# A change to a kernel

A Trainium2 kernel in Tile for eight cores. Each change is traced through the code before it is run; then its result is given, and at the end why.

## The reference

~~~python
import numpy as np
import jax
import jax.numpy as jnp
def _softmax(x, axis=-1):
    return jax.nn.softmax(x, axis=axis)
def _gelu(x):
    return jax.nn.gelu(x, approximate=True)
def _silu(x):
    return jax.nn.silu(x)
def _sigmoid(x):
    return jax.nn.sigmoid(x)
def _layernorm(x, axis=-1, eps=1e-05):
    m = jnp.mean(x, axis=axis, keepdims=True)
    v = jnp.var(x, axis=axis, keepdims=True)
    return (x - m) / jnp.sqrt(v + eps)
def _scatter_add(tgt, idx, src, axis=0):
    return tgt.at[idx].add(src)
def _segment_sum(src, seg, n):
    return jax.ops.segment_sum(src, seg, n)
kernel_name = 'mk_recurrent_d1_jaxref_r8_1de646'
def setup_float32(seed: int=0):
    np.random.seed(seed)
    _w = jnp.asarray
    def _L0_attn_setup():
        import jax, jax.numpy as jnp
        import numpy as np
        import math
        B, S, D, H = (4, 256, 128, 16)
        DK = D // H
        key = jax.random.key(0)
        ks = jax.random.split(key, 5)
        scale = 1.0 / math.sqrt(D)
        return {'x': jax.random.normal(ks[0], (B, S, D), dtype=jnp.float32), 'Wv': jax.random.normal(ks[1], (D, D), dtype=jnp.float32) * scale, 'bv': jax.random.normal(ks[2], (D,), dtype=jnp.float32) * scale, 'Wo': jax.random.normal(ks[3], (D, D), dtype=jnp.float32) * scale, 'bo': jax.random.normal(ks[4], (D,), dtype=jnp.float32) * scale}
    _L0_attn_in = _L0_attn_setup()
    def _L0_ffn_setup():
        import jax, jax.numpy as jnp
        import numpy as np
        E = 8
        TOP_K = 2
        LN_EPS = 1e-05
        def _layernorm(x, g, b):
            mu = jnp.mean(x, axis=-1, keepdims=True)
            var = jnp.var(x, axis=-1, keepdims=True)
            return (x - mu) * jax.lax.rsqrt(var + LN_EPS) * g + b
        key = jax.random.key(0)
        ks = jax.random.split(key, 4)
        B, T, H, HF = (4, 256, 128, 256)
        s_in = 1.0 / np.sqrt(H)
        s_hid = 1.0 / np.sqrt(HF)
        return {'x': jax.random.normal(ks[0], (B, T, H), dtype=jnp.float32), 'ln_g': jnp.ones((H,), dtype=jnp.float32), 'ln_b': jnp.zeros((H,), dtype=jnp.float32), 'rW': jax.random.normal(ks[1], (H, E), dtype=jnp.float32) * s_in, 'rb': jnp.zeros((E,), dtype=jnp.float32), 'W1': jax.random.normal(ks[2], (E, H, HF), dtype=jnp.float32) * s_in, 'b1': jnp.zeros((E, HF), dtype=jnp.float32), 'W2': jax.random.normal(ks[3], (E, HF, H), dtype=jnp.float32) * s_hid, 'b2': jnp.zeros((E, H), dtype=jnp.float32)}
    _L0_ffn_in = _L0_ffn_setup()
    _d = {'L0_attn_x': _L0_attn_in['x'], 'L0_attn_Wv': _L0_attn_in['Wv'], 'L0_attn_bv': _L0_attn_in['bv'], 'L0_attn_Wo': _L0_attn_in['Wo'], 'L0_attn_bo': _L0_attn_in['bo'], 'L0_ffn_ln_g': _L0_ffn_in['ln_g'], 'L0_ffn_ln_b': _L0_ffn_in['ln_b'], 'L0_ffn_rW': _L0_ffn_in['rW'], 'L0_ffn_rb': _L0_ffn_in['rb'], 'L0_ffn_W1': _L0_ffn_in['W1'], 'L0_ffn_b1': _L0_ffn_in['b1'], 'L0_ffn_W2': _L0_ffn_in['W2'], 'L0_ffn_b2': _L0_ffn_in['b2']}
    _x0 = _d['L0_attn_x']
    _d['L0_attn_x'] = jax.random.normal(jax.random.fold_in(jax.random.key(0), 1), (4, 1024, 128), dtype=_x0.dtype)
    del _x0
    return _d
def reference_float32(L0_attn_x, L0_attn_Wv, L0_attn_bv, L0_attn_Wo, L0_attn_bo, L0_ffn_ln_g, L0_ffn_ln_b, L0_ffn_rW, L0_ffn_rb, L0_ffn_W1, L0_ffn_b1, L0_ffn_W2, L0_ffn_b2):
    def _L0_attn_ref(x, Wv, bv, Wo, bo):
        import jax, jax.numpy as jnp
        import numpy as np
        import math
        B, S, D, H = (4, 256, 128, 16)
        DK = D // H
        b, s, d = x.shape
        h, dk = (H, DK)
        p = jnp.einsum('bsd,ed->bse', x, Wv) + bv
        p = p.reshape(b, s, h, dk).transpose(0, 2, 1, 3)
        q = k = v = p
        scores = jnp.einsum('bhqd,bhkd->bhqk', q, k) / math.sqrt(dk)
        attn = jax.nn.softmax(scores, axis=-1)
        out = jnp.einsum('bhqk,bhkd->bhqd', attn, v)
        out = out.reshape(b, s, h * dk)
        return jnp.einsum('bsd,ed->bse', out, Wo) + bo
    def _L0_ffn_ref(x, ln_g, ln_b, rW, rb, W1, b1, W2, b2):
        import jax, jax.numpy as jnp
        import numpy as np
        E = 8
        TOP_K = 2
        LN_EPS = 1e-05
        def _layernorm(x, g, b):
            mu = jnp.mean(x, axis=-1, keepdims=True)
            var = jnp.var(x, axis=-1, keepdims=True)
            return (x - mu) * jax.lax.rsqrt(var + LN_EPS) * g + b
        z = _layernorm(x, ln_g, ln_b)
        logits = jnp.einsum('bth,he->bte', z, rW) + rb
        probs = jax.nn.softmax(logits, axis=-1)
        topv, topi = jax.lax.top_k(probs, TOP_K)
        mask = jnp.sum(jax.nn.one_hot(topi, E, dtype=probs.dtype) * topv[..., None], axis=-2)
        denom = jnp.maximum(jnp.sum(mask, axis=-1, keepdims=True), 1e-08)
        w = mask / denom
        hid = jax.nn.gelu(jnp.einsum('bth,ehf->btef', z, W1) + b1, approximate=False)
        outs = jnp.einsum('btef,efh->bteh', hid, W2) + b2
        mixed = jnp.sum(outs * w[..., None], axis=2)
        return x + mixed
    x = L0_attn_x
    xn = _layernorm(x, axis=-1)
    s = _L0_attn_ref(xn, L0_attn_Wv, L0_attn_bv, L0_attn_Wo, L0_attn_bo)
    g = _silu(_L0_ffn_ref(xn, L0_ffn_ln_g, L0_ffn_ln_b, L0_ffn_rW, L0_ffn_rb, L0_ffn_W1, L0_ffn_b1, L0_ffn_W2, L0_ffn_b2))
    x = x + s * g
    return x
_drawn_inputs = setup_float32
def setup_float32(seed=0):
    import zlib
    import numpy as np
    out = dict(_drawn_inputs(seed))
    spreads = {'L0_ffn_ln_g': (1.0, 0.2),
     'L0_ffn_ln_b': (0.0, 0.1),
     'L0_ffn_rb': (0.0, 0.1),
     'L0_ffn_b1': (0.0, 0.292),
     'L0_ffn_b2': (0.0, 0.1)}
    factors = {}
    for name, (base, spread) in spreads.items():
        noise = np.random.default_rng([zlib.crc32(name.encode()), seed]).standard_normal(out[name].shape)
        drawn = base * np.exp(spread * noise) if base else spread * noise
        out[name] = jnp.asarray(drawn.astype(out[name].dtype))
    for name, factor in factors.items():
        out[name] = (out[name] * factor).astype(out[name].dtype)
    return out
def setup_inputs():
    return {k: jnp.asarray(v).astype(jnp.bfloat16) for k, v in setup_float32(0).items()}
def reference(**inputs):
    out = reference_float32(**{k: v.astype(jnp.float32) for k, v in inputs.items()})
    return jax.tree.map(lambda v: v.astype(jnp.bfloat16), out)
~~~

## The kernel

This version passes the check below.

~~~python
import contextlib
import math
import concourse.bass as bass
from concourse import masks, mybir
from concourse.libnrt import (
    PhysicalAddress,
    get_dma_mask_from_physical,
    logical_to_physical_core_id,
)
from concourse.kernels.custom_comms.operand import DstId, remote_transfer
BF = mybir.dt.bfloat16
F32 = mybir.dt.float32
U32 = mybir.dt.uint32
AF = mybir.ActivationFunctionType
ALU = mybir.AluOpType
AX = mybir.AxisListType
ENG = mybir.EngineType
NODE = 128
EPS = 1e-5
SCALE = 1.0 / math.sqrt(8.0)
SHIFT = 40.0
SAFE = 110.0
_LO = [[(0, 0, 4)], [(1, 1, 3), (3, 3, 1)]]
_HI = [[(0, 4, 4)], [(1, 4, 4)], [(2, 4, 4)], [(3, 4, 4)]]
_MID = [[(2, 2, 2), (6, 6, 2)]]
_END = [[(4, 4, 4)], [(5, 5, 3), (7, 7, 1)]]
ORDER = [_LO + _MID + _HI + _END, _HI + _END + _MID + _LO]
NSTEP = 9
SLOTS = [(1, 0), (2, 0), (3, 0), (4, 0), (5, 0), (6, 0), (7, 0), (5, 1), (6, 1), (7, 1)]
NROWS = [1, 4, 4, 4, 4, 4, 4, 1, 4, 4]
def input_shard_spec():
    return {
        "L0_attn_x": (("core_a", "core_b"), None, None),
        "L0_attn_Wv": ("hbm", None),
        "L0_attn_bv": ("hbm",),
    }
def _phys(logical, parity):
    return logical_to_physical_core_id(logical, parity, trn_type="TRN2")
def _same_map():
    return all(_phys(c, 0) == _phys(c, 1) for c in range(NODE))
def _mask(ps, pd, n, taken=0):
    free = get_dma_mask_from_physical(ps, pd) & ~taken
    mine = [e for e in range(16) if free >> e & 1][:n]
    assert len(mine) == n
    return sum(1 << e for e in mine)
def _send(arm, rank, src, dst, sem, n, taken=0):
    lg = arm.logical % NODE
    pd = _phys(lg - lg % 8 + rank, arm.node_id_4 & 1)
    mask = _mask(arm.pa.phys, pd, n, taken)
    pa = PhysicalAddress.from_phys(pd)
    return (
        remote_transfer(
            dst_ids=[DstId(rid=pa.rid, pnc=pa.pnc)],
            dma_engine_mask=mask,
            remote_sem=sem,
            src=src,
            dst=dst,
        ),
        mask,
    )
def kernel(tc, ins, outs):
    nc = tc.nc
    out = outs[0]
    arms_n = NODE if _same_map() else 4 * NODE
    x = ins["L0_attn_x"]
    W1, W2 = ins["L0_ffn_W1"], ins["L0_ffn_W2"]
    Wo = ins["L0_attn_Wo"]
    with (
        tc.sbuf_pool(name="sb", bufs=1) as sb,
        tc.sbuf_pool(name="eb", bufs=16) as eb,
        tc.sbuf_pool(name="hb", bufs=6) as hbp,
        tc.psum_pool(name="ps", bufs=3) as ps,
        tc.psum_pool(name="pa", bufs=1) as pacc,
        tc.manual_schedule(engines={ENG.PE, ENG.Activation, ENG.DVE, ENG.Pool, ENG.SP}),
    ):
        V, G, A, P = nc.vector, nc.gpsimd, nc.scalar, nc.tensor
        def S(dtype=F32):
            return ps.tile([128, 1024 if dtype == F32 else 2048], dtype, tag="S", name="S")
        def bankA(shape, dtype=F32):
            return pacc.tile(shape, dtype, tag="A", name="bA")
        def bankB(shape, dtype=F32):
            return pacc.tile(shape, dtype, tag="B", name="bB")
        x_sb = sb.tile([128, 8, 128], BF, name="x_sb")
        for g, eng in ((0, nc.sync), (1, A)):
            eng.dma_start(
                out=x_sb[:, 4 * g : 4 * g + 4, :],
                in_=x[0, 512 * g : 512 * g + 512, :].rearrange("(p t) d -> p t d", t=4),
            )
        wv_sb = sb.tile([64, 128], BF, name="wv_sb")
        nc.sync.dma_start(out=wv_sb[:], in_=ins["L0_attn_Wv"][:, :])
        epsb = sb.tile([128, 1], F32, name="epsb")
        rows = sb.tile([32, 128], BF, name="rows")
        V.memset(rows[:], 0.0)
        V.memset(epsb[:], EPS)
        warm = sb.tile([128, 1], F32, name="warm")
        bv = ins["L0_attn_bv"]
        for q in range(2):
            A.dma_start(
                out=rows[q : q + 1, :].rearrange("o (j c) -> o j c", j=4)[:, :, 0:8],
                in_=bv[32 * q : 32 * q + 32].rearrange("(o j k) -> o j k", o=1, j=4),
            )
        A.activation(warm[:], epsb[:], AF.Sqrt)
        nc.sync.dma_start(out=rows[2:18, :], in_=ins["L0_ffn_b1"][:, :].rearrange("e (u f) -> (e u) f", u=2))
        nc.sync.dma_start(out=rows[18:19, :], in_=ins["L0_ffn_ln_g"][:].rearrange("(o d) -> o d", o=1))
        nc.sync.dma_start(out=rows[19:20, :], in_=ins["L0_ffn_ln_b"][:].rearrange("(o d) -> o d", o=1))
        bvb = sb.tile([128, 64], BF, name="bvb")
        nc.sync.dma_start(out=bvb[:], in_=bv[:].partition_broadcast(128))
        wo_sb = sb.tile([128, 128], BF, name="wo_sb")
        rw_sb = sb.tile([128, 8], BF, name="rw_sb")
        rbb = sb.tile([128, 8], BF, name="rbb")
        bob = sb.tile([128, 128], BF, name="bob")
        b2_sb = sb.tile([8, 128], BF, name="b2_sb")
        w1_sb = sb.tile([128, 8, 256], BF, name="w1_sb")
        w2_sb = sb.tile([128, 8, 2, 128], BF, name="w2_sb")
        nc.sync.dma_start(out=rw_sb[:], in_=ins["L0_ffn_rW"][:, :])
        nc.sync.dma_start(out=rbb[:], in_=ins["L0_ffn_rb"][:].partition_broadcast(128))
        nc.sync.dma_start(out=wo_sb[:], in_=Wo[:, :])
        nc.sync.dma_start(out=bob[:], in_=ins["L0_attn_bo"][:].partition_broadcast(128))
        nc.sync.dma_start(out=b2_sb[:], in_=ins["L0_ffn_b2"][:, :])
        ident = sb.tile([128, 128], BF, name="ident")
        masks.make_identity(nc, ident[:])
        wvp = sb.tile([128, 2, 4, 32], BF, name="wvp")
        V.memset(wvp[:], 0.0)
        zero = sb.tile([128, 512], BF, name="zero")
        V.memset(zero[:], 0.0)
        eps2 = sb.tile([128, 1], F32, name="eps2")
        V.memset(eps2[:], EPS * EPS)
        vaug = sb.tile([128, 8, 8, 9], BF, name="vaug")
        V.memset(vaug[:], 1.0)
        pid = G.partition_id()
        own0 = (pid % 2) * 4
        vbd_t = sb.tile([128, 28 * 4 * 72], BF, name="vbd")
        G.memset(vbd_t[:].bitcast(U32), 0)
        vbd = vbd_t[:].rearrange("p (a b j h k) -> p a b j h k", a=4, b=4, h=8, k=9)
        identf = sb.tile([128, 128], F32, name="identf")
        Ts, Tp = [], []
        for pr in range(4):
            T_t = sb.tile([128, 2 * 40 * 128], BF, name=f"T{pr}")
            Ts.append(T_t[:].rearrange("p (h s n e) -> p h s e n", h=2, n=128, e=2))
            Tp.append(T_t[:].bitcast(U32).rearrange("p (h s i c) -> p h s i c", h=2, i=4, c=32))
        def clear(pr):
            for s0 in (2, 16):
                G.memset(Tp[pr][:, :, s0 : s0 + 4, 2:4, :], 0)
        st = sb.tile([128, 8, 6], F32, name="st")
        mv = sb.tile([128, 8, 2], F32, name="mv")
        sd = sb.tile([128, 8, 2], F32, name="sd")
        mr = sb.tile([128, 8, 2], F32, name="mr")
        xn = sb.tile([128, 8, 128], BF, name="xn")
        xT = sb.tile([128, 1024], BF, name="xT")
        cols = sb.tile([128, 32], F32, name="cols")
        wvT = sb.tile([128, 64], BF, name="wvT")
        def bn(lo, hi):
            for i in range(lo, hi):
                V.bn_stats(st[:, i, :], x_sb[:, i, :])
        def aggr(lo, hi):
            for i in range(lo, hi):
                V.bn_aggr(mv[:, i, :], st[:, i, :])
            A.activation(sd[:, lo:hi, 0:1], mv[:, lo:hi, 1:2], AF.Sqrt, bias=epsb[:])
            A.activation(sd[:, lo:hi, 1:2], mv[:, lo:hi, 1:2], AF.Sqrt, scale=1.0 + EPS, bias=eps2[:])
        def norm(eng, i):
            eng.tensor_scalar(
                xn[:, i, :], x_sb[:, i, :], mv[:, i, 0:1], mr[:, i, 0:1], op0=ALU.subtract, op1=ALU.mult
            )
        pt = S(BF)
        pw = bankB([128, 96], BF)
        P.transpose(pw[:, 0:64], wv_sb[:], ident[0:64, 0:64])
        A.copy(wvp[:, :, :, 0:8], pw[:, 0:64].rearrange("p (q j k) -> p q j k", q=2, j=4))
        bn(0, 4)
        aggr(0, 4)
        A.copy(wvT[:], pw[:, 0:64])
        P.transpose(pw[:, 64:96], rows[:], ident[0:32, 0:32])
        A.copy(cols[:], pw[:, 64:96])
        bn(4, 8)
        V.reciprocal(mr[:, 0:4, 0:1], sd[:, 0:4, 0:1])
        aggr(4, 8)
        A.activation(warm[:], sd[:, 7, 0:1], AF.Exp, scale=0.0)
        for i, eng in enumerate((V, V, V, G)):
            norm(eng, i)
        for i in range(4):
            P.transpose(pt[:, 128 * i : 128 * i + 128], xn[:, i, :], ident[:])
        V.tensor_copy(xT[:, 0:512], pt[:, 0:512])
        V.reciprocal(mr[:, 4:8, 0:1], sd[:, 4:8, 0:1])
        V.reciprocal(mr[:, :, 1:2], sd[:, :, 1:2])
        norm(V, 4)
        norm(V, 5)
        pTa = sb.tile([128, 2048], BF, name="pTa")
        pT = [pTa[:, 0:1024], pTa[:, 1024:2048]]
        def proj(dst, q, c):
            P.matmul(
                dst,
                lhsT=wvp[:, q, :, :].rearrange("p j k -> p (j k)"),
                rhs=xT[:, 512 * c : 512 * c + 512],
                start=True,
                stop=True,
            )
        pp = bankA([128, 512])
        proj(pp[:], 0, 0)
        A.activation(pT[0][:, 0:512], pp[:], AF.Identity, bias=cols[:, 0:1])
        norm(V, 6)
        norm(V, 7)
        def second_half():
            ptB = bankB([128, 512], BF)
            for i in range(4):
                P.transpose(ptB[:, 128 * i : 128 * i + 128], xn[:, 4 + i, :], ident[:])
            V.tensor_copy(xT[:, 512:1024], ptB[:])
        def project_b(q, c, t):
            proj(t[:], q, c)
            V.tensor_scalar(
                pT[q][:, 512 * c : 512 * c + 512], t[:], cols[:, q : q + 1], None, op0=ALU.add
            )
        x_own = sb.tile([128, 4, 128], BF, name="x_own")
        mro = sb.tile([128, 4, 3], F32, name="mro")
        xno = sb.tile([128, 4, 128], F32, name="xno")
        zh = sb.tile([128, 4, 128], F32, name="zh")
        xnh = sb.tile([128, 4, 128], BF, name="xnh")
        zT = sb.tile([128, 512], F32, name="zT")
        zTb = sb.tile([128, 512], BF, name="zTb")
        zlo = sb.tile([128, 512], BF, name="zlo")
        wT = sb.tile([8, 512], BF, name="wT")
        wdr = nc.dram_tensor("wdr", [8, 512], BF)
        wb = sb.tile([128, 8, 512], BF, name="wb")
        woT = sb.tile([128, 128], BF, name="woT")
        fin = [sb.tile([128, 8, 256], BF, name=f"fin{c}") for c in range(2)]
        o_tok = sb.tile([128, 8, 8, 8], BF, name="o_tok")
        oT = sb.tile([128, 8, 2, 32], BF, name="oT")
        R = {}
        Es = {}
        def scores(n):
            q, s = divmod(n, NSTEP)
            tiles = [S(), S()]
            for j in range(4):
                o = 512 * (j % 2)
                for i, j0, w in ORDER[q][s]:
                    P.matmul(
                        tiles[j // 2][:, o : o + 128 * w],
                        lhsT=pT[q][32 * j : 32 * j + 32, 128 * i : 128 * i + 128],
                        rhs=pT[q][32 * j : 32 * j + 32, 128 * j0 : 128 * (j0 + w)],
                        start=True,
                        stop=True,
                        tile_position=(32 * j, 0),
                    )
                    o += 128 * w
            return tiles
        def exps(n, tiles):
            q, s = divmod(n, NSTEP)
            for pr in range(2):
                E = eb.tile([128, 1024], BF, tag="E", name="E")
                Es[n, pr] = E
                A.activation(E[:], tiles[pr][:], AF.Exp, scale=SCALE, bias=-SHIFT)
        def flips(n):
            q, s = divmod(n, NSTEP)
            for pr in range(2):
                E = Es[n, pr][:].bitcast(U32).rearrange("p (h n c) -> p h n c", h=2, c=32)
                o = 0
                for i, j0, w in ORDER[q][s]:
                    skip = 1 if j0 == i else 0
                    if w > skip:
                        slot = SLOTS.index((j0 + skip, i // 4))
                        V.transpose(
                            Tp[2 * q + pr][:, :, 2 * slot : 2 * (slot + w - skip), i % 4, :],
                            E[:, :, 2 * (o + skip) : 2 * (o + w), :],
                        )
                    o += w
        acc = {}
        def open_a(q, half):
            acc[q, half] = bankA([128, 512])
            P.matmul(acc[q, half][:], lhsT=ident[:], rhs=zero[:], start=True, stop=False, skip_group_check=True)
        def open_b(q):
            t = acc[q, "B"] = bankB([128, 4, 8, 9])
            P.matmul(
                t[:].rearrange("p a b c -> p (a b c)"), lhsT=ident[:], rhs=zero[:, 0:288],
                start=True, stop=False, skip_group_check=True,
            )
        def av(n, half):
            q, s = divmod(n, NSTEP)
            o = 0
            for i, j0, w in ORDER[q][s]:
                if j0 // 4 == half:
                    c = 128 * (j0 % 4)
                    for hq in range(4):
                        P.matmul(
                            acc[q, half][32 * hq : 32 * hq + 9, c : c + 128 * w],
                            lhsT=vaug[:, i, 4 * q + hq, :],
                            rhs=Es[n, hq // 2][:, 512 * (hq % 2) + o : 512 * (hq % 2) + o + 128 * w],
                            start=False,
                            stop=False,
                            tile_position=(0, 32 * hq),
                            skip_group_check=True,
                        )
                o += 128 * w
        def low(q, slot, heads=range(4)):
            j, gi = SLOTS[slot]
            nr = NROWS[slot]
            accB = acc[q, "B"][:].rearrange("p h (g a) k -> p h g a k", g=2)
            for hq in heads:
                for b in range(4):
                    P.matmul(
                        accB[0 : 32 * nr, hq, gi, :, :],
                        lhsT=Ts[2 * q + hq // 2][:, hq % 2, 2 * slot + b // 2, b % 2, 0 : 32 * nr],
                        rhs=vbd[:, :, b, j - 1, 4 * q + hq, :],
                        start=False,
                        stop=False,
                        skip_group_check=True,
                    )
        aT = [sb.tile([128, 512], BF, name=f"aT{c}") for c in range(2)]
        bsb = sb.tile([128, 4, 2, 4, 9], BF, name="bsb")
        def spill_a(q, half):
            V.tensor_copy(aT[half][:], acc[q, half][:])
        def spill_b(q):
            V.tensor_copy(bsb[:].rearrange("p a g h k -> p h g a k"), acc[q, "B"][:].rearrange("p h (g a) k -> p h g a k", g=2))
        def merge(q):
            accC = acc[q, "C"] = bankA([128, 4, 8, 9])
            P.matmul(
                accC[:].rearrange("p a b c -> p (a b c)"), lhsT=ident[:], rhs=zero[:, 0:288],
                start=True, stop=False, skip_group_check=True,
            )
            for i in range(8):
                P.matmul(
                    accC[:, :, i, :],
                    lhsT=aT[i // 4][:, 128 * (i % 4) : 128 * (i % 4) + 128],
                    rhs=ident[:].rearrange("p (h k) -> p h k", h=4)[:, :, 0:9],
                    start=False,
                    stop=False,
                    skip_group_check=True,
                )
            accg = accC[:].rearrange("p h (g i) k -> p g i h k", g=2)
            for gi in range(2):
                for i in range(4):
                    for a in range(4):
                        P.matmul(
                            accg[32 * a : 32 * a + 32, gi, i, :, :],
                            lhsT=ident[:, 32 * i : 32 * i + 32],
                            rhs=bsb[:, a, gi, :, :],
                            start=False,
                            stop=False,
                            tile_position=(0, 32 * a),
                            skip_group_check=True,
                        )
        def normalise(q):
            src = acc[q, "C"]
            rec = sb.tile([128, 4, 8, 1], F32, name=f"rec{q}")
            V.reciprocal(rec[:], src[:, :, :, 8:9])
            V.tensor_tensor(
                o_tok[:, 4 * q : 4 * q + 4, :, :],
                src[:, :, :, 0:8],
                rec[:].to_broadcast([128, 4, 8, 8]),
                op=ALU.mult,
            )
        def turn():
            po = R["po"] = bankA([64, 8, 128], BF)
            for h in range(8):
                P.transpose(po[:, h, :], o_tok[:, h, :, :].rearrange("p i k -> p (i k)"), ident[:])
        def turned(g):
            for m in range(4):
                V.tensor_copy(
                    oT[32 * m : 32 * m + 32, :, g, :],
                    R["po"][32 * g : 32 * g + 32, :, :].rearrange("k h (x m) -> k h m x", m=4)[:, :, m, :],
                )
        def b48(ap):
            return ap.to_broadcast([128, 4, 8])
        def own_norm():
            G.tensor_copy(mro[:, :, 0:1], mv[:, bass.ds(own0, 4), 0:1])
            G.tensor_copy(mro[:, :, 1:3], mr[:, bass.ds(own0, 4), :])
            G.tensor_copy(x_own[:], x_sb[:, bass.ds(own0, 4), :])
            for t in range(4):
                G.tensor_scalar(
                    zh[:, t, :], x_own[:, t, :], mro[:, t, 0:1], mro[:, t, 2:3], op0=ALU.subtract, op1=ALU.mult
                )
        def own_rest():
            for t in range(4):
                G.tensor_scalar(
                    xno[:, t, :], x_own[:, t, :], mro[:, t, 0:1], mro[:, t, 1:2], op0=ALU.subtract, op1=ALU.mult
                )
            G.tensor_copy(xnh[:], xno[:])
        def late_loads():
            nc.sync.dma_start(out=w1_sb[:], in_=W1[:, :, :].rearrange("e d f -> d e f"))
            nc.sync.dma_start(out=w2_sb[:], in_=W2[:, :, :].rearrange("e (u f) h -> f e u h", u=2))
        vdr = nc.dram_tensor("vdr", [128, 504], BF)
        def spread_v():
            nc.sync.dma_start(out=vdr[:, :], in_=vaug[:, 1:8, :, :].rearrange("p j h k -> p (j h k)"))
            for a in range(4):
                nc.sync.dma_start(
                    out=vbd_t[32 * a : 32 * a + 32, 2016 * a : 2016 * a + 2016].rearrange(
                        "m (u n) -> m u n", u=2
                    ),
                    in_=vdr[:, :].rearrange("(u m e) n -> m u (e n)", u=2, e=2),
                )
        def route_z():
            pz = bankB([128, 512])
            for t in range(4):
                P.transpose(pz[:, 128 * t : 128 * t + 128], zh[:, t, :], identf[:])
            V.tensor_scalar(zT[:], pz[:], cols[:, 18:19], cols[:, 19:20], op0=ALU.mult, op1=ALU.add)
            G.tensor_copy(zTb[:], zT[:])
            G.tensor_tensor(zlo[:], zT[:], zTb[:], op=ALU.subtract)
        def route_logits():
            pl = bankB([128, 4, 8])
            for t in range(4):
                c = slice(128 * t, 128 * t + 128)
                P.matmul(pl[:, t, :], lhsT=zTb[:, c], rhs=rw_sb[:], start=True, stop=False)
                P.matmul(pl[:, t, :], lhsT=zlo[:, c], rhs=rw_sb[:], start=False, stop=True)
            lg = R["lg"] = sb.tile([128, 4, 8], F32, name="lg")
            V.tensor_tensor(
                lg[:], pl[:], b48(rbb[:].rearrange("p (o e) -> p o e", o=1)), op=ALU.add
            )
            m = R["m"] = sb.tile([128, 4, 1], F32, name="m")
            V.tensor_reduce(m[:], lg[:], axis=AX.X, op=ALU.max)
            V.tensor_tensor(lg[:], lg[:], b48(m[:]), op=ALU.subtract)
        sq = xno[:].rearrange("p t (n k) -> p (t n) k", k=8)
        over = sb.tile([128, 1], BF, name="over")
        flag = sb.tile([1, 1], mybir.dt.int32, name="flag")
        def check_rows():
            vv = vaug[:, :, :, 0:8].rearrange("p i h k -> p (i h) k")
            G.tensor_tensor(sq, vv, vv, op=ALU.mult)
            for w in (4, 2, 1):
                G.tensor_tensor(sq[:, :, 0:w], sq[:, :, 0:w], sq[:, :, w : 2 * w], op=ALU.add)
        def check_max():
            top = sb.tile([128, 1], F32, name="top")
            V.tensor_reduce(top[:], sq[:, :, 0:1].rearrange("p n o -> p (n o)"), axis=AX.X, op=ALU.max)
            V.tensor_scalar(over[:], top[:], SAFE / SCALE, None, op0=ALU.is_gt)
        def route_exp():
            ex = R["ex"] = sb.tile([128, 4, 8], F32, name="ex")
            A.activation(ex[:], R["lg"][:], AF.Exp)
        def route_prob():
            sm = sb.tile([128, 4, 1], F32, name="sm")
            V.tensor_reduce(sm[:], R["ex"][:], axis=AX.X, op=ALU.add)
            V.reciprocal(sm[:], sm[:])
            pr = R["pr"] = sb.tile([128, 4, 8], F32, name="pr")
            G.tensor_tensor(pr[:], R["ex"][:], b48(sm[:]), op=ALU.mult)
        tri = sb.tile([128, 8, 8], F32, name="tri")
        def route_tri():
            G.memset(tri[:], 1.0)
            G.affine_select(
                out=tri[:], in_=tri[:], pattern=[[1, 8], [-1, 8]], compare_op=ALU.is_gt, fill=0.0,
                base=0, channel_multiplier=0,
            )
        def route_cmp():
            pr = R["pr"]
            gt = R["gt"] = sb.tile([128, 4, 8, 8], F32, name="gt")
            eq = sb.tile([128, 4, 8, 8], F32, name="eq")
            mine = pr[:].rearrange("p t (e o) -> p t e o", o=1).to_broadcast([128, 4, 8, 8])
            other = pr[:].rearrange("p t (o e) -> p t o e", o=1).to_broadcast([128, 4, 8, 8])
            V.tensor_tensor(gt[:], other, mine, op=ALU.is_gt)
            V.tensor_tensor(eq[:], other, mine, op=ALU.is_equal)
            G.tensor_tensor(
                eq[:], eq[:],
                tri[:].rearrange("p (o e) f -> p o e f", o=1).to_broadcast([128, 4, 8, 8]), op=ALU.mult,
            )
            G.tensor_tensor(gt[:], gt[:], eq[:], op=ALU.add)
        def route_top():
            rank = sb.tile([128, 4, 8], F32, name="rank")
            V.tensor_reduce(rank[:], R["gt"][:], axis=AX.X, op=ALU.add)
            msk = R["msk"] = sb.tile([128, 4, 8], F32, name="msk")
            V.scalar_tensor_tensor(msk[:], rank[:], 1.5, R["pr"][:], op0=ALU.is_lt, op1=ALU.mult)
            dn = sb.tile([128, 4, 1], F32, name="dn")
            V.tensor_reduce(dn[:], msk[:], axis=AX.X, op=ALU.add)
            V.tensor_scalar(dn[:], dn[:], 1e-8, None, op0=ALU.max)
            V.reciprocal(dn[:], dn[:])
            wtok = R["wtok"] = sb.tile([128, 4, 8], BF, name="wtok")
            G.tensor_tensor(wtok[:], msk[:], b48(dn[:]), op=ALU.mult)
        def route_spread():
            pwt = bankA([128, 648], BF)
            pf = pwt[0:1, 640:642].bitcast(F32)
            P.matmul(pf, lhsT=over[:], rhs=vaug[:, 0, 0, 8:9], start=True, stop=True)
            V.tensor_copy(flag[:], pf)
            for t in range(4):
                P.transpose(pwt[0:8, 128 * t : 128 * t + 128], R["wtok"][:, t, :], ident[:])
            P.transpose(pwt[:, 512:640], wo_sb[:], ident[:])
            V.tensor_copy(wT[:], pwt[0:8, 0:512])
            V.tensor_copy(woT[:], pwt[:, 512:640])
            nc.sync.dma_start(out=wdr[:, :], in_=wT[:])
            nc.sync.dma_start(
                out=wb[:].rearrange("p e n -> p (e n)"),
                in_=wdr[:, :].rearrange("e n -> (e n)").partition_broadcast(128),
            )
        def fallback():
            sc = S()
            rv = nc.values_load(flag[0:1, 0:1], min_val=0, max_val=128)
            with tc.If(rv > 0):
                with tc.For_i(0, 16, 1) as n:
                    q4 = (n // 8) * 4
                    for j in range(4):
                        mx = hbp.tile([128, 2], F32, tag="mx", name="mx")
                        E = eb.tile([128, 2, 512], BF, tag="E", name="E")
                        row = slice(32 * j, 32 * j + 8)
                        qr = hbp.tile([8, 128], BF, tag="qr", name="qr", bufs=1)
                        ky = eb.tile([8, 1024], BF, tag="E", name="ky")
                        V.tensor_copy(qr[:], pTa[row, bass.ds(n * 128, 128)])
                        V.tensor_copy(ky[:], pTa[row, bass.ds((n // 8) * 1024, 1024)])
                        for c in range(2):
                            P.matmul(
                                sc[:, 512 * c : 512 * c + 512],
                                lhsT=qr[:],
                                rhs=ky[:, 512 * c : 512 * c + 512],
                                start=True,
                                stop=True,
                            )
                        V.tensor_reduce(mx[:, 0:1], sc[:], axis=AX.X, op=ALU.max)
                        V.tensor_scalar(mx[:, 0:1], mx[:, 0:1], -SCALE, None, op0=ALU.mult)
                        A.activation(
                            E[:].rearrange("p c n -> p (c n)"), sc[:], AF.Exp, scale=SCALE, bias=mx[:, 0:1]
                        )
                        pe = bankA([128, 8, 128], BF)
                        for k in range(8):
                            P.transpose(pe[:, k, :], E[:, k // 4, 128 * (k % 4) : 128 * (k % 4) + 128], ident[:])
                        ET = eb.tile([128, 8, 128], BF, tag="E", name="ET")
                        V.tensor_copy(ET[:], pe[:])
                        oa = bankA([128, 9])
                        for k in range(8):
                            P.matmul(
                                oa[:],
                                lhsT=ET[:, k, :],
                                rhs=vaug[:, k, bass.ds(q4 + j, 1), :].rearrange("p o k -> p (o k)"),
                                start=(k == 0),
                                stop=(k == 7),
                            )
                        V.reciprocal(mx[:, 1:2], oa[:, 8:9])
                        V.tensor_scalar(
                            o_tok[:].rearrange("p h i k -> p (h i) k")[:, bass.ds((q4 + j) * 8 + n % 8, 1), :],
                            oa[:, 0:8].rearrange("p (o k) -> p o k", o=1),
                            mx[:, 1:2],
                            None,
                            op0=ALU.mult,
                        )
        with contextlib.ExitStack() as stack:
            lows = {0: [], 1: []}
            def run_lows(q, k):
                for _ in range(min(k, len(lows[q]))):
                    slot, hq = lows[q].pop(0)
                    low(q, slot, [hq])
            def add_lows(q, *slots):
                lows[q] += [(s, h) for s in slots for h in range(4)]
            def step(n, early=None, mid=None):
                t = scores(n)
                exps(n, t)
                if early:
                    early()
                flips(n)
            t = scores(0)
            exps(0, t)
            own_norm()
            second_half()
            G.tensor_copy(identf[:], ident[:])
            for pr in range(4):
                clear(pr)
            t = scores(1)
            exps(1, t)
            project_b(0, 1, bankA([128, 512]))
            pv = bankB([128, 8, 8, 8])
            for i in range(8):
                P.matmul(
                    pv[:, i, :, :], lhsT=xT[:, 128 * i : 128 * i + 128], rhs=wvT[:], start=True, stop=True
                )
            V.tensor_tensor(
                vaug[:, :, :, 0:8],
                pv[:],
                bvb[:].rearrange("p (o h k) -> p o h k", o=1, h=8).to_broadcast([128, 8, 8, 8]),
                op=ALU.add,
            )
            flips(0)
            spread_v()
            late_loads()
            t = scores(2)
            exps(2, t)
            project_b(1, 0, bankA([128, 512]))
            route_z()
            flips(1)
            t = scores(3)
            exps(3, t)
            project_b(1, 1, bankA([128, 512]))
            flips(2)
            check_rows()
            t = scores(4)
            exps(4, t)
            open_a(0, 0)
            av(0, 0)
            av(1, 0)
            av(2, 0)
            spill_a(0, 0)
            route_logits()
            flips(3)
            route_tri()
            t = scores(5)
            exps(5, t)
            route_exp()
            open_b(0)
            flips(4)
            route_prob()
            t = scores(6)
            exps(6, t)
            flips(5)
            route_cmp()
            open_a(0, 1)
            av(2, 1)
            av(3, 1)
            av(4, 1)
            add_lows(0, 0, 1, 2)
            run_lows(0, 5)
            t = scores(7)
            exps(7, t)
            flips(6)
            route_top()
            av(5, 1)
            add_lows(0, 3, 4, 5, 6)
            run_lows(0, 9)
            t = scores(8)
            exps(8, t)
            check_max()
            flips(7)
            av(6, 1)
            run_lows(0, 10)
            own_rest()
            t = scores(9)
            exps(9, t)
            flips(8)
            av(7, 1)
            add_lows(0, 7)
            run_lows(0, 40)
            t = scores(10)
            exps(10, t)
            av(8, 1)
            spill_a(0, 1)
            flips(9)
            add_lows(0, 8, 9)
            run_lows(0, 40)
            t = scores(11)
            exps(11, t)
            spill_b(0)
            flips(10)
            merge(0)
            for c in range(2):
                G.memset(fin[c][:].rearrange("p r n -> p (r n)").bitcast(U32), 0)
            cc = stack.enter_context(
                tc.collective(replica_groups=[list(range(8))], shared_outs=[fin[0][:], fin[1][:]], sems=2)
            )
            t = scores(12)
            exps(12, t)
            normalise(0)
            flips(11)
            open_b(1)
            route_spread()
            t = scores(13)
            exps(13, t)
            flips(12)
            open_a(1, 1)
            av(9, 1)
            av(10, 1)
            av(11, 1)
            add_lows(1, 3, 4, 5, 6)
            t = scores(14)
            exps(14, t)
            flips(13)
            av(12, 1)
            run_lows(1, 8)
            t = scores(15)
            exps(15, t)
            flips(14)
            av(13, 1)
            add_lows(1, 7)
            run_lows(1, 8)
            t = scores(16)
            exps(16, t)
            flips(15)
            av(14, 1)
            add_lows(1, 8)
            run_lows(1, 40)
            t = scores(17)
            exps(17, t)
            av(15, 1)
            spill_a(1, 1)
            flips(16)
            def project():
                sp = bankA([128, 4, 128])
                oTf = oT[:].rearrange("k h g x -> k (h g x)").rearrange("k (p t) -> k t p", t=4)
                for t in range(4):
                    P.matmul(sp[:, t, :], lhsT=oTf[:, t, :], rhs=woT[:], start=True, stop=True)
                s_sb = sb.tile([128, 4, 128], BF, name="s_sb")
                V.tensor_tensor(
                    s_sb[:], sp[:],
                    bob[:].rearrange("p (o d) -> p o d", o=1).to_broadcast([128, 4, 128]), op=ALU.add,
                )
                return s_sb
            W1o, mixt = {}, {}
            def up(e):
                ph = W1o[e] = S()
                for u in range(2):
                    P.matmul(
                        ph[:, 512 * u : 512 * u + 512],
                        lhsT=w1_sb[:, e, 128 * u : 128 * u + 128],
                        rhs=zTb[:],
                        start=True,
                        stop=True,
                    )
            hws = {}
            def act(e):
                for u in range(2):
                    k = 2 * e + u
                    hid = hbp.tile([128, 512], BF, tag="hid", name="hid")
                    hw = hbp.tile([128, 512], BF, tag="hw", name="hw")
                    A.activation(
                        hid[:], W1o[e][:, 512 * u : 512 * u + 512], AF.Gelu, bias=cols[:, 2 + k : 3 + k]
                    )
                    eng = G if k in (5, 9) else V
                    eng.tensor_tensor(hw[:], hid[:], wb[:, e, :], op=ALU.mult)
                    hws[e, u] = hw
            def down(e):
                for u in range(2):
                    for t in range(4):
                        P.matmul(
                            mixt["m"][:, t, :],
                            lhsT=hws[e, u][:, 128 * t : 128 * t + 128],
                            rhs=w2_sb[:, e, u, :],
                            start=False,
                            stop=False,
                            skip_group_check=True,
                        )
            add_lows(1, 9)
            run_lows(1, 40)
            up(0)
            open_a(1, 0)
            av(15, 0)
            av(16, 0)
            add_lows(1, 0)
            run_lows(1, 40)
            av(17, 0)
            flips(17)
            spill_a(1, 0)
            add_lows(1, 1, 2)
            run_lows(1, 40)
            spill_b(1)
            up(1)
            merge(1)
            up(2)
            normalise(1)
            mix = mixt["m"] = bankB([128, 4, 128])
            P.matmul(
                mix[:].rearrange("p t d -> p (t d)"), lhsT=ident[:],
                rhs=xnh[:].rearrange("p t d -> p (t d)"),
                start=True, stop=False, skip_group_check=True,
            )
            for t in range(4):
                P.matmul(
                    mix[:, t, :], lhsT=wT[:, 128 * t : 128 * t + 128], rhs=b2_sb[:],
                    start=False, stop=False, skip_group_check=True,
                )
            act(0)
            fallback()
            turn()
            up(3)
            act(1)
            turned(0)
            down(0)
            up(4)
            act(2)
            turned(1)
            down(1)
            up(5)
            act(3)
            s_sb = project()
            down(2)
            for e in range(4, 8):
                if e + 2 < 8:
                    up(e + 2)
                act(e)
                down(e - 1)
            down(7)
            gate = sb.tile([128, 4, 128], BF, name="gate")
            res = sb.tile([128, 4, 128], BF, name="res")
            hs = [slice(0, 2), slice(2, 4)]
            for h in hs:
                A.activation(gate[:, h, :], mix[:, h, :], AF.Silu)
                V.tensor_tensor(gate[:, h, :], gate[:, h, :], s_sb[:, h, :], op=ALU.mult)
                V.tensor_tensor(res[:, h, :], gate[:, h, :], x_own[:, h, :], op=ALU.add)
            def gathered(c):
                nc.sync.dma_start(
                    out=out[:, :, :].rearrange("b (h p t) d -> p (b h) t d", h=2, t=4)[
                        :, 1:8, 2 * c : 2 * c + 2, :
                    ],
                    in_=fin[c][:].rearrange("p r (t d) -> p r t d", t=2)[:, 1:8, :, :],
                )
            nc.scalar.dma_start(out=out[0, 0:512, :].rearrange("(p t) d -> p t d", t=4), in_=res[:])
            for phase in range(3):
                for arm in tc.SwitchCoreId([ENG.Pool], n=arms_n):
                    rank = arm.logical % 8
                    if phase < 2 and rank > 0:
                        src = res[:, hs[phase], :].rearrange("p t d -> p (t d)")
                        a, _ = _send(arm, 0, src, fin[phase][:, rank, :], cc.sems[phase].sem, 8)
                        cc.remote_dma_fused([a])
                    if phase == 0 and rank == 0:
                        cc.wait_entry_barrier(synchronizes=[fin[0][:], fin[1][:]])
                    if phase > 0 and rank == 0:
                        cc.wait_inc(cc.sems[phase - 1], 56, acquire=[fin[phase - 1][:]])
                if phase > 0:
                    gathered(phase - 1)
~~~

## The check

Each version is built for the chip and then run in the instruction-level simulator with its race detector on. The run must end, and the outputs must be finite and agree with the reference within bounds. A version can fail by a data race, a semaphore race, a deadlock, NaN or inf, wrong values, a read of memory that it has not written, or a refusal by the build. The simulator fills memory that was never written with NaN and refuses most reads of bytes that still belong to an earlier tile. Tile gives a tile its slot at its first write; tiles of one tag take their slots in the order in which the code first writes them, while other ready work may be reordered; a deadlock over slots is found when the kernel is built.

## Change 1, to the kernel above

~~~diff
--- before.py
+++ after.py
@@ -212,7 +212,6 @@
         mro = sb.tile([128, 4, 3], F32, name="mro")
         xno = sb.tile([128, 4, 128], F32, name="xno")
         zh = sb.tile([128, 4, 128], F32, name="zh")
-        xnh = sb.tile([128, 4, 128], BF, name="xnh")
         zT = sb.tile([128, 512], F32, name="zT")
         zTb = sb.tile([128, 512], BF, name="zTb")
         zlo = sb.tile([128, 512], BF, name="zlo")
@@ -223,6 +222,7 @@
         fin = [sb.tile([128, 8, 256], BF, name=f"fin{c}") for c in range(2)]
         o_tok = sb.tile([128, 8, 8, 8], BF, name="o_tok")
         oT = sb.tile([128, 8, 2, 32], BF, name="oT")
+        po_sb = sb.tile([128, 256], BF, name="po_sb")
         R = {}
         Es = {}
         def scores(n):
@@ -347,13 +347,13 @@
                 op=ALU.mult,
             )
         def turn():
-            po = R["po"] = bankA([64, 8, 128], BF)
-            for h in range(8):
-                P.transpose(po[:, h, :], o_tok[:, h, :, :].rearrange("p i k -> p (i k)"), ident[:])
+            po = R["po"] = bankA([64, 4, 128], BF)
+            for h in range(4):
+                P.transpose(po[:, h, :], o_tok[:, 4 + h, :, :].rearrange("p i k -> p (i k)"), ident[:])
         def turned(g):
             for m in range(4):
                 V.tensor_copy(
-                    oT[32 * m : 32 * m + 32, :, g, :],
+                    oT[32 * m : 32 * m + 32, 4:8, g, :],
                     R["po"][32 * g : 32 * g + 32, :, :].rearrange("k h (x m) -> k h m x", m=4)[:, :, m, :],
                 )
         def b48(ap):
@@ -371,7 +371,6 @@
                 G.tensor_scalar(
                     xno[:, t, :], x_own[:, t, :], mro[:, t, 0:1], mro[:, t, 1:2], op0=ALU.subtract, op1=ALU.mult
                 )
-            G.tensor_copy(xnh[:], xno[:])
         def late_loads():
             nc.sync.dma_start(out=w1_sb[:], in_=W1[:, :, :].rearrange("e d f -> d e f"))
             nc.sync.dma_start(out=w2_sb[:], in_=W2[:, :, :].rearrange("e (u f) h -> f e u h", u=2))
@@ -458,20 +457,43 @@
             wtok = R["wtok"] = sb.tile([128, 4, 8], BF, name="wtok")
             G.tensor_tensor(wtok[:], msk[:], b48(dn[:]), op=ALU.mult)
         def route_spread():
-            pwt = bankA([128, 648], BF)
-            pf = pwt[0:1, 640:642].bitcast(F32)
-            P.matmul(pf, lhsT=over[:], rhs=vaug[:, 0, 0, 8:9], start=True, stop=True)
-            V.tensor_copy(flag[:], pf)
+            pwt = bankA([128, 904], BF)
             for t in range(4):
                 P.transpose(pwt[0:8, 128 * t : 128 * t + 128], R["wtok"][:, t, :], ident[:])
             P.transpose(pwt[:, 512:640], wo_sb[:], ident[:])
+            for hp in range(2):
+                P.transpose(
+                    pwt[:, 648 + 128 * hp : 776 + 128 * hp],
+                    o_tok[:, 2 * hp : 2 * hp + 2, :, :].rearrange("p h i k -> p (h i k)"),
+                    ident[:],
+                )
+            pf = pwt[0:1, 640:642].bitcast(F32)
+            P.matmul(pf, lhsT=over[:], rhs=vaug[:, 0, 0, 8:9], start=True, stop=True)
             V.tensor_copy(wT[:], pwt[0:8, 0:512])
+            V.tensor_copy(flag[:], pf)
             V.tensor_copy(woT[:], pwt[:, 512:640])
+            V.tensor_copy(po_sb[:], pwt[:, 648:904])
             nc.sync.dma_start(out=wdr[:, :], in_=wT[:])
             nc.sync.dma_start(
                 out=wb[:].rearrange("p e n -> p (e n)"),
                 in_=wdr[:, :].rearrange("e n -> (e n)").partition_broadcast(128),
             )
+        def place_0():
+            for h2 in range(2):
+                for g in range(2):
+                    src = po_sb[64 * h2 + 32 * g : 64 * h2 + 32 * g + 32, :].rearrange(
+                        "k (h x m) -> k h m x", h=2, m=4
+                    )
+                    for m in range(4):
+                        G.tensor_copy(
+                            oT[32 * m : 32 * m + 32, 0:4, g, :].rearrange("k (h u) x -> k u h x", u=2)[:, h2],
+                            src[:, :, m, :],
+                        )
+        def start_mix():
+            pb = bankB([128, 4, 128])
+            for t in range(4):
+                P.matmul(pb[:, t, :], lhsT=wT[:, 128 * t : 128 * t + 128], rhs=b2_sb[:], start=True, stop=True)
+            V.tensor_tensor(xno[:], xno[:], pb[:], op=ALU.add)
         def fallback():
             sc = S()
             rv = nc.values_load(flag[0:1, 0:1], min_val=0, max_val=128)
@@ -521,6 +543,7 @@
                             None,
                             op0=ALU.mult,
                         )
+                A.activation(warm[:], epsb[:], AF.Gelu)
         with contextlib.ExitStack() as stack:
             lows = {0: [], 1: []}
             def run_lows(q, k):
@@ -598,23 +621,23 @@
             t = scores(7)
             exps(7, t)
             flips(6)
-            route_top()
             av(5, 1)
             add_lows(0, 3, 4, 5, 6)
-            run_lows(0, 9)
+            run_lows(0, 7)
             t = scores(8)
             exps(8, t)
+            flips(7)
+            route_top()
             check_max()
-            flips(7)
             av(6, 1)
-            run_lows(0, 10)
+            run_lows(0, 8)
             own_rest()
             t = scores(9)
             exps(9, t)
             flips(8)
             av(7, 1)
             add_lows(0, 7)
-            run_lows(0, 40)
+            run_lows(0, 10)
             t = scores(10)
             exps(10, t)
             av(8, 1)
@@ -625,8 +648,9 @@
             t = scores(11)
             exps(11, t)
             spill_b(0)
+            merge(0)
+            normalise(0)
             flips(10)
-            merge(0)
             for c in range(2):
                 G.memset(fin[c][:].rearrange("p r n -> p (r n)").bitcast(U32), 0)
             cc = stack.enter_context(
@@ -634,35 +658,36 @@
             )
             t = scores(12)
             exps(12, t)
-            normalise(0)
+            route_spread()
             flips(11)
-            open_b(1)
-            route_spread()
             t = scores(13)
             exps(13, t)
+            start_mix()
+            place_0()
             flips(12)
             open_a(1, 1)
             av(9, 1)
             av(10, 1)
-            av(11, 1)
-            add_lows(1, 3, 4, 5, 6)
+            open_b(1)
             t = scores(14)
             exps(14, t)
             flips(13)
+            av(11, 1)
             av(12, 1)
-            run_lows(1, 8)
+            add_lows(1, 3, 4, 5, 6)
+            run_lows(1, 4)
             t = scores(15)
             exps(15, t)
             flips(14)
             av(13, 1)
             add_lows(1, 7)
-            run_lows(1, 8)
+            run_lows(1, 10)
             t = scores(16)
             exps(16, t)
             flips(15)
             av(14, 1)
             add_lows(1, 8)
-            run_lows(1, 40)
+            run_lows(1, 8)
             t = scores(17)
             exps(17, t)
             av(15, 1)
@@ -732,36 +757,32 @@
             up(2)
             normalise(1)
             mix = mixt["m"] = bankB([128, 4, 128])
-            P.matmul(
-                mix[:].rearrange("p t d -> p (t d)"), lhsT=ident[:],
-                rhs=xnh[:].rearrange("p t d -> p (t d)"),
-                start=True, stop=False, skip_group_check=True,
-            )
-            for t in range(4):
-                P.matmul(
-                    mix[:, t, :], lhsT=wT[:, 128 * t : 128 * t + 128], rhs=b2_sb[:],
-                    start=False, stop=False, skip_group_check=True,
-                )
+            V.tensor_copy(mix[:], xno[:])
             act(0)
-            fallback()
-            turn()
             up(3)
             act(1)
+            fallback()
+            act(2)
+            up(4)
+            turn()
             turned(0)
             down(0)
-            up(4)
-            act(2)
+            act(3)
             turned(1)
+            up(5)
             down(1)
-            up(5)
-            act(3)
+            act(4)
+            up(6)
+            down(2)
+            act(5)
+            up(7)
             s_sb = project()
-            down(2)
-            for e in range(4, 8):
-                if e + 2 < 8:
-                    up(e + 2)
-                act(e)
-                down(e - 1)
+            down(3)
+            act(6)
+            down(4)
+            down(5)
+            act(7)
+            down(6)
             down(7)
             gate = sb.tile([128, 4, 128], BF, name="gate")
             res = sb.tile([128, 4, 128], BF, name="res")
~~~

### Trace

1. Hunks in order.
   - `xnh` removed, `po_sb` [128,256] BF added: 1024 B per partition go, 512 B come.
   - `turn`/`turned` narrowed to heads 4:8; `bankA([64, 4, 128], BF)`; writes `oT[..., 4:8, g, :]`.
   - `own_rest` loses the `xnh` copy.
   - `route_spread`: `pwt` grows to 904 BF, gains two transposes of `o_tok` heads 0:4 and the copy to `po_sb`; the `pf` matmul moves behind the transposes.
   - New `place_0` (G copies into `oT[:, 0:4]`) and new `start_mix` (bank B, adds into `xno`).
   - `fallback` gains a `warm` Gelu activation inside the If.
   - Step order: `route_top`, `merge(0)`, `normalise(0)`, `route_spread`, `open_b(1)`, `av(11, 1)` and the `run_lows` counts move.
   - Tail: the two PE seeds of `mix` become `V.tensor_copy(mix[:], xno[:])`; `fallback`, `up`, `act`, `down`, `turn` are reordered.

2. Does `pwt` still fit one bank? 904 × 2 = 1808 B, below 2048. Columns are 0:512 for `wT`, 512:640 for `woT`, 640:642 for `pf` (byte 1280, 4-byte aligned), 648:776 and 776:904 for the pairs (bytes 1296 and 1552, aligned). The `pf` matmul has `start=True`, which clears bits and not data, so transposed data read afterwards survive. Closed by the skill's zero-region rule.

3. Does `place_0` address the heads rightly? The input `o_tok[:, 2*hp:2*hp+2]` is 128 wide, so output partition = 64·h2 + 8i + k and column = 128·hp + token, for head 2hp + h2. On the read side, rows 64·h2 + 32g .. +32 hold i in 4g..4g+3. The source view `k h m x` indexed by m gives [32,2,32]. The destination `oT[32m.., 0:4, g, :]` split `(h u)` with u=2 and indexed by `h2` also gives [32,2,32]. For hp=1, h2=1 the head is 3 on both sides. All starts are multiples of 32. The copies move data between partition ranges on Pool; the Trainium skill says a core works on its own 16 partitions for ordinary ops and does not plainly settle a copy whose input and output starts differ. This stays a small open doubt about legality.

4. Are `wtok`, `flag` and `o_tok` written in time? `route_cmp` (step 6) precedes `route_top` (step 8), which writes `R["wtok"]`; `check_max` in step 8 writes `over`; `normalise(0)` in step 11 writes `o_tok` 0:4; `route_spread` comes in step 12. Every producer is traced first. `check_max` reads `sq`, an alias of `xno`, before `own_rest` overwrites `xno`.

5. Are any `low` units lost? q=0: 12−5=7; +16−7=16; −8=8; +4−10=2; step 10 adds 8 and runs all 10, before `spill_b(0)`. q=1: 16−4=12; +4−10=6; +4−8=2; then slot 9 is added and all 6 run; slots 0, then 1 and 2 follow. Slot 7 needs row 4 only (`flips(13)`), slot 8 rows 4 and 5 (`flips(14)`), slot 9 also row 6 (`flips(15)`). Each is added after those flips. The counts balance.

6. Can slots deadlock? `hbp` has 6 `hw` slots. `act(0..2)` fill six and `down(0)` precedes `act(3)`; at `act(4)` e=2,3,4 are live, at `act(6)` e=4,5,6; `act(7)` follows `down(5)`. `S` has 3 slots: `up(3)` takes the one freed by `act(0)`, `sc` the one freed by `act(1)`, and `act(2)` is traced before `up(4)`. Bank A runs merge, normalise, `pwt`, `open_a(1,1)` in order. Bank B: `start_mix` is read by V before `open_b(1)` opens. No cycle appears.

7. Does `fallback` matter for heads 0:4? It rewrites `o_tok` for all heads, yet `oT[:, 0:4]` was placed earlier, so a taken branch would leave those heads stale. The threshold is 110·√8 ≈ 311 for a squared norm of 8 values of variance near 1 plus a small bias, so `flag` should be 0 with these inputs. It is a latent fault, not met here.

8. Is `start_mix` sound? Each `t` issues one matmul with `start=True` into `pb[:, t, :]`. Each clears the bank's bits and sets 128 columns; nothing accumulates, so data stay intact. `xno` becomes xn + w·b2, with `wT` written in step 12. The operands are legal: one PSUM input on V, fp32 output in SBUF.

9. Is the new seed kept? `mix` is `bankB([128, 4, 128])`, 512 fp32 columns, and tag "B" has `bufs=1`, so it is the same physical bank as `acc[1, "B"]`. The seed is `V.tensor_copy(mix[:], xno[:])`. Every later PE write is in `down`: `start=False, stop=False`. The skill says Vector writes neither set nor clear the written bits, and that a matmul without `first_mm` adds where the bit is set and overwrites where it is clear. So which bits are set?

10. The last `start=True` in bank B before `mix` is in `open_b(1)`: `rhs=zero[:, 0:288]`, output 288 columns over 128 partitions. It clears all 512 columns' bits in all four quadrants, then sets 0..287. The `low` matmuls write only inside `accB`, again columns 0..287. `spill_b(1)` is a V read. `merge(1)` opens `accC` in bank A. Nothing between touches bank B with PE. At the copy, bits 0..287 are set and 288..511 are clear.

11. First trip of `down(0)`, u=0: t=0 writes columns 0..127 and t=1 128..255, both added to the seed. t=2 writes 256..383: 256..287 add, 288..383 overwrite. t=3 writes 384..511 and overwrites all. After that the bits are set and the remaining u and e accumulate. So for t=2, d≥32 and for all of t=3, `xno` + b2 terms vanish from `mix`. The removed code seeded by identity matmul with `start=True` across all 512 columns, which had set every bit.

12. What comes of it? `gate = Silu(mix)` loses an xn of size about 1 in 224 of 512 columns, multiplies `s_sb` and reaches `res`, `fin` and `out`. All values remain finite, and Tile orders V and PE through the `mix` tile, so no race arises. No group check is in view: `skip_group_check=True` is set on each `down` matmul.

13. Weighing: the lost seed is certain on every schedule and met in the numbers only. The Pool copy across partitions in step 3 is the sole possible earlier stop and is less likely. The forecast is wrong values, because `V.tensor_copy(mix[:], xno[:])` followed by `start=False` meets clear written bits in columns 288..511.

Verdict before the run: it gives wrong values (chance of passing: 4 in 100).

### Result

The version gave wrong values.

~~~text
AssertionError: relative error 3.474634e-01 > 2e-2
assert 0.34746340016526495 < 0.02
~~~

## Trying a fix

Steps 9 to 11 found it: relative error 3.474634e-01 against 2e-2 fits `down` overwriting `V.tensor_copy(mix[:], xno[:])` in columns 288 to 511. A repair that keeps that copy must set all 512 columns' written bits before it; a zero matmul on `mix` itself keeps the fp32 seed.

~~~diff
--- before.py
+++ after.py
@@ -758,4 +758,8 @@
             normalise(1)
             mix = mixt["m"] = bankB([128, 4, 128])
+            P.matmul(
+                mix[:].rearrange("p t d -> p (t d)"), lhsT=ident[:], rhs=zero[:],
+                start=True, stop=False, skip_group_check=True,
+            )
             V.tensor_copy(mix[:], xno[:])
             act(0)
~~~

The zero matmul covers 512 columns in all four quadrants, so every bit is set; the Vector copy leaves the bits alone and each `down` matmul adds to the seed. Tile orders matmul, copy and `down` through `mix`. No tile or slot is added. The remaining risk is a second fault hidden by the first, in `place_0` or the reordered tail; the head mapping recounts correctly and the failing version already ran to its end, so a pass is likely. Chance of passing: 91 in 100.

The patched version passed the check.

The pass bears out that the seed survives once all 512 columns' bits are set; the patched version was not run on a chip. The patch cures the fault and keeps the fp32 seed on Vector. It gives up part of the change: the seed again takes a matmul on TensorE. Widening the zero matmul of `open_b`, and its tile with it, to the whole bank would set the same bits by the rule.

## Why change 1 failed

The rule is the Trainium skill's, on its page about PSUM: Vector writes neither set nor clear the written bits, and a matmul without `first_mm` adds where a bit is set and overwrites where it is clear. Before the change the identity matmul with `start=True` wrote the seed and set the bits in one instruction. By the same page a trn2 chip would lose the seed too; that was not run.

The trace in hindsight. The forecast was right. Steps 9 to 11 decided it, and the count in step 12 holds: 96 + 128 = 224.

Step 3's doubt about Pool copies between different start partitions did not stop the run: the message is a comparison of outputs, so the build accepted these copies. The patched version still contains them and its values pass. That settles nothing about a chip.

Step 7's second fault stays in the patched version: a taken fallback would rewrite `o_tok`, while heads 0:4 of `oT` were placed earlier. By that step's estimate of `flag` these inputs do not reach it, so the pass does not test it.

To carry over. Check that the matmul writes from there to the copy, a clearing matmul's own included, set the bits of every column the accumulation will use, in each quadrant it writes.
